# Issuing part of the score-bank mask matmuls one step earlier on the tensor engine in the eight-head attention layer

A Trainium2 kernel in raw Bass, reviewed for correctness before it was run.

## The reference

~~~python
import numpy as np
import jax
import jax.numpy as jnp
def _softmax(x, axis=-1):
    return jax.nn.softmax(x, axis=axis)
def _gelu(x):
    return jax.nn.gelu(x, approximate=True)
def _silu(x):
    return jax.nn.silu(x)
def _sigmoid(x):
    return jax.nn.sigmoid(x)
def _layernorm(x, axis=-1, eps=1e-05):
    m = jnp.mean(x, axis=axis, keepdims=True)
    v = jnp.var(x, axis=axis, keepdims=True)
    return (x - m) / jnp.sqrt(v + eps)
def _scatter_add(tgt, idx, src, axis=0):
    return tgt.at[idx].add(src)
def _segment_sum(src, seg, n):
    return jax.ops.segment_sum(src, seg, n)
kernel_name = 'mk_adj_preln_d4_adj_r2_1e66c8'
def setup_inputs(seed: int=0):
    np.random.seed(seed)
    _w = jnp.asarray
    def _rec_inputs():
        import jax
        import jax.numpy as jnp
        _gk = jax.random.key(seed)
        x = -7.109e-05 + 0.9999 * jax.random.normal(jax.random.fold_in(_gk, 1), (128, 64, 256), jnp.float32)
        _a = jax.random.bernoulli(jax.random.fold_in(_gk, 2), 0.0625, (128, 64, 64))
        adj = _a
        return (x, adj)
    x, adj = _rec_inputs()
    def _L0_gnn_setup():
        import jax, jax.numpy as jnp
        import numpy as np
        B, S, D, H = (1024, 64, 256, 8)
        HD = D // H
        SCALE = float(1.0 / np.sqrt(HD))
        def _static_masks():
            sq = np.arange(64)
            r = sq // 8
            f = sq % 8
            ri, rj = (r[:, None], r[None, :])
            fi, fj = (f[:, None], f[None, :])
            dr = np.abs(ri - rj)
            df = np.abs(fi - fj)
            eye = np.eye(64, dtype=bool)
            file_m = fi == fj
            rank_m = ri == rj
            diag_m = ri - fi == rj - fj
            adiag_m = ri + fi == rj + fj
            knight_m = (dr == 2) & (df == 1) | (dr == 1) & (df == 2) | eye
            king_m = (dr <= 1) & (df <= 1)
            return np.stack([file_m, rank_m, diag_m, adiag_m, knight_m, king_m])
        STATIC = jnp.asarray(_static_masks())
        EYE = jnp.eye(S, dtype=bool)
        key = jax.random.key(seed)
        ks = jax.random.split(key, 7)
        x = jax.random.normal(ks[0], (B, S, D), jnp.float32)
        ray_mask = jax.random.bernoulli(ks[1], 0.15, (B, S, S))
        attack_mask = jax.random.bernoulli(ks[2], 0.1, (B, S, S))
        s = 1.0 / np.sqrt(D)
        def lin(k):
            k1, k2 = jax.random.split(k)
            W = jax.random.uniform(k1, (D, D), jnp.float32, -s, s)
            b = jax.random.uniform(k2, (D,), jnp.float32, -s, s)
            return (W, b)
        Wq, bq = lin(ks[3])
        Wk, bk = lin(ks[4])
        Wv, bv = lin(ks[5])
        Wo, bo = lin(ks[6])
        return dict(x=x, ray_mask=ray_mask, attack_mask=attack_mask, Wq=Wq, bq=bq, Wk=Wk, bk=bk, Wv=Wv, bv=bv, Wo=Wo, bo=bo)
    _L0_gnn_all = _L0_gnn_setup()
    _L0_gnn_in = {k: v for k, v in _L0_gnn_all.items() if k in ('Wq', 'bq', 'Wk', 'bk', 'Wv', 'bv', 'Wo', 'bo')}
    del _L0_gnn_all
    def _L1_gnn_setup():
        import jax, jax.numpy as jnp
        import numpy as np
        QUERY_DIM = 256
        HEADS = 4
        DIM_HEAD = 64
        INNER = HEADS * DIM_HEAD
        B, N = (4, 1024)
        key = jax.random.key(seed)
        ks = jax.random.split(key, 6)
        s = 1.0 / np.sqrt(QUERY_DIM)
        x = jax.random.normal(ks[0], (B, N, QUERY_DIM), dtype=jnp.float32)
        adjacency_mask = jax.random.randint(ks[1], (B, N, N), 0, 2) > 0
        Wq = jax.random.normal(ks[2], (QUERY_DIM, INNER), dtype=jnp.float32) * s
        Wk = jax.random.normal(ks[3], (QUERY_DIM, INNER), dtype=jnp.float32) * s
        Wv = jax.random.normal(ks[4], (QUERY_DIM, INNER), dtype=jnp.float32) * s
        Wo = jax.random.normal(ks[5], (INNER, QUERY_DIM), dtype=jnp.float32) * (1.0 / np.sqrt(INNER))
        bo = jnp.zeros((QUERY_DIM,), dtype=jnp.float32)
        return {'x': x, 'adjacency_mask': adjacency_mask, 'Wq': Wq, 'Wk': Wk, 'Wv': Wv, 'Wo': Wo, 'bo': bo}
    _L1_gnn_all = _L1_gnn_setup()
    _L1_gnn_in = {k: v for k, v in _L1_gnn_all.items() if k in ('Wq', 'Wk', 'Wv', 'Wo', 'bo')}
    del _L1_gnn_all
    def _L2_gnn_setup():
        import jax, jax.numpy as jnp
        import numpy as np
        B, N, IN, OUT, H = (16, 512, 256, 256, 4)
        key = jax.random.key(seed)
        ks = jax.random.split(key, 10)
        s = 0.03
        return {'h': jax.random.normal(ks[0], (B, N, IN), jnp.float32), 'adj': jax.random.randint(ks[1], (B, N, N), 0, 2) > 0, 'W': jax.random.normal(ks[2], (H, OUT, IN), jnp.float32) * s, 'bW': jax.random.normal(ks[3], (H, OUT), jnp.float32) * s, 'attn': jax.random.normal(ks[4], (H, OUT, OUT), jnp.float32) * s, 'A_w': jax.random.normal(ks[5], (OUT, OUT * H), jnp.float32) * s, 'fc_w': jax.random.normal(ks[6], (OUT, IN), jnp.float32) * s, 'g1_w': jax.random.normal(ks[7], (OUT, OUT), jnp.float32) * s, 'g2_w': jax.random.normal(ks[8], (OUT, OUT), jnp.float32) * s, 'gbias': jax.random.normal(ks[9], (OUT,), jnp.float32) * s}
    _L2_gnn_all = _L2_gnn_setup()
    _L2_gnn_in = {k: v for k, v in _L2_gnn_all.items() if k in ('W', 'bW', 'attn', 'A_w', 'fc_w', 'g1_w', 'g2_w', 'gbias')}
    del _L2_gnn_all
    def _L3_gnn_setup():
        import jax, jax.numpy as jnp
        import numpy as np
        HEAD_NUM = 8
        THRESHOLD = 0.1
        NEG = -10000000000.0
        COS_EPS = 1e-08
        B, S, D = (8, 512, 256)
        D_OUT = 256
        key = jax.random.key(seed)
        ks = jax.random.split(key, 12)
        embs = jax.random.normal(ks[0], (B, S, D), dtype=jnp.float32)
        lengths = jax.random.randint(ks[1], (B,), S // 2, S + 1)
        pad = jnp.arange(S)[None, :] >= lengths[:, None]
        score_mask = pad[:, :, None] | pad[:, None, :]
        sc = 1.0 / np.sqrt(D)
        mk = lambda k, shp: jax.random.normal(k, shp, dtype=jnp.float32) * sc
        return {'embs': embs, 'score_mask': score_mask, 'map_w': mk(ks[2], (D, D)), 'map_b': jnp.zeros((D,), jnp.float32), 'q_w': mk(ks[3], (D, D)), 'q_b': jnp.zeros((D,), jnp.float32), 'k_w': mk(ks[4], (D, D)), 'k_b': jnp.zeros((D,), jnp.float32), 'gcn_map_w': mk(ks[5], (D_OUT, D)), 'gcn_map_b': jnp.zeros((D_OUT,), jnp.float32), 'gcn_W': jax.random.normal(ks[6], (D_OUT // HEAD_NUM, D_OUT // HEAD_NUM), dtype=jnp.float32) * (1.0 / np.sqrt(D_OUT // HEAD_NUM))}
    _L3_gnn_all = _L3_gnn_setup()
    _L3_gnn_in = {k: v for k, v in _L3_gnn_all.items() if k in ('map_w', 'map_b', 'q_w', 'q_b', 'k_w', 'k_b', 'gcn_map_w', 'gcn_map_b', 'gcn_W')}
    del _L3_gnn_all
    return {'x': x, 'adj': adj, 'L0_gnn_Wq': _L0_gnn_in['Wq'], 'L0_gnn_bq': _L0_gnn_in['bq'], 'L0_gnn_Wk': _L0_gnn_in['Wk'], 'L0_gnn_bk': _L0_gnn_in['bk'], 'L0_gnn_Wv': _L0_gnn_in['Wv'], 'L0_gnn_bv': _L0_gnn_in['bv'], 'L0_gnn_Wo': _L0_gnn_in['Wo'], 'L0_gnn_bo': _L0_gnn_in['bo'], 'L1_gnn_Wq': _L1_gnn_in['Wq'], 'L1_gnn_Wk': _L1_gnn_in['Wk'], 'L1_gnn_Wv': _L1_gnn_in['Wv'], 'L1_gnn_Wo': _L1_gnn_in['Wo'], 'L1_gnn_bo': _L1_gnn_in['bo'], 'L2_gnn_W': _L2_gnn_in['W'], 'L2_gnn_bW': _L2_gnn_in['bW'], 'L2_gnn_attn': _L2_gnn_in['attn'], 'L2_gnn_A_w': _L2_gnn_in['A_w'], 'L2_gnn_fc_w': _L2_gnn_in['fc_w'], 'L2_gnn_g1_w': _L2_gnn_in['g1_w'], 'L2_gnn_g2_w': _L2_gnn_in['g2_w'], 'L2_gnn_gbias': _L2_gnn_in['gbias'], 'L3_gnn_map_w': _L3_gnn_in['map_w'], 'L3_gnn_map_b': _L3_gnn_in['map_b'], 'L3_gnn_q_w': _L3_gnn_in['q_w'], 'L3_gnn_q_b': _L3_gnn_in['q_b'], 'L3_gnn_k_w': _L3_gnn_in['k_w'], 'L3_gnn_k_b': _L3_gnn_in['k_b'], 'L3_gnn_gcn_map_w': _L3_gnn_in['gcn_map_w'], 'L3_gnn_gcn_map_b': _L3_gnn_in['gcn_map_b'], 'L3_gnn_gcn_W': _L3_gnn_in['gcn_W']}
def reference(x, adj, L0_gnn_Wq, L0_gnn_bq, L0_gnn_Wk, L0_gnn_bk, L0_gnn_Wv, L0_gnn_bv, L0_gnn_Wo, L0_gnn_bo, L1_gnn_Wq, L1_gnn_Wk, L1_gnn_Wv, L1_gnn_Wo, L1_gnn_bo, L2_gnn_W, L2_gnn_bW, L2_gnn_attn, L2_gnn_A_w, L2_gnn_fc_w, L2_gnn_g1_w, L2_gnn_g2_w, L2_gnn_gbias, L3_gnn_map_w, L3_gnn_map_b, L3_gnn_q_w, L3_gnn_q_b, L3_gnn_k_w, L3_gnn_k_b, L3_gnn_gcn_map_w, L3_gnn_gcn_map_b, L3_gnn_gcn_W):
    import jax
    import jax.numpy as jnp
    def _L0_gnn_ref(x, ray_mask, attack_mask, Wq, bq, Wk, bk, Wv, bv, Wo, bo):
        import jax, jax.numpy as jnp
        import numpy as np
        B, S, D, H = (1024, 64, 256, 8)
        HD = D // H
        SCALE = float(1.0 / np.sqrt(HD))
        def _static_masks():
            sq = np.arange(64)
            r = sq // 8
            f = sq % 8
            ri, rj = (r[:, None], r[None, :])
            fi, fj = (f[:, None], f[None, :])
            dr = np.abs(ri - rj)
            df = np.abs(fi - fj)
            eye = np.eye(64, dtype=bool)
            file_m = fi == fj
            rank_m = ri == rj
            diag_m = ri - fi == rj - fj
            adiag_m = ri + fi == rj + fj
            knight_m = (dr == 2) & (df == 1) | (dr == 1) & (df == 2) | eye
            king_m = (dr <= 1) & (df <= 1)
            return np.stack([file_m, rank_m, diag_m, adiag_m, knight_m, king_m])
        STATIC = jnp.asarray(_static_masks())
        EYE = jnp.eye(S, dtype=bool)
        Bn = x.shape[0]
        def split_heads(t):
            return t.reshape(Bn, S, H, HD).transpose(0, 2, 1, 3)
        q = split_heads(x @ Wq.T + bq)
        k = split_heads(x @ Wk.T + bk)
        v = split_heads(x @ Wv.T + bv)
        scores = jnp.einsum('bhsd,bhtd->bhst', q, k) * SCALE
        mask = jnp.concatenate([jnp.broadcast_to(STATIC[None], (Bn, 6, S, S)), (ray_mask | EYE)[:, None], (attack_mask | EYE)[:, None]], axis=1)
        scores = jnp.where(mask, scores, jnp.float32(-1000000000.0))
        attn = jax.nn.softmax(scores, axis=-1)
        out = jnp.einsum('bhst,bhtd->bhsd', attn, v)
        out = out.transpose(0, 2, 1, 3).reshape(Bn, S, D)
        return out @ Wo.T + bo
    def _L1_gnn_ref(x, adjacency_mask, Wq, Wk, Wv, Wo, bo):
        import jax, jax.numpy as jnp
        import numpy as np
        QUERY_DIM = 256
        HEADS = 4
        DIM_HEAD = 64
        INNER = HEADS * DIM_HEAD
        B, N = (4, 1024)
        scale = DIM_HEAD ** (-0.5)
        def split_heads(t):
            b, n, _ = t.shape
            return t.reshape(b, n, HEADS, DIM_HEAD).transpose(0, 2, 1, 3)
        q = split_heads(x @ Wq)
        k = split_heads(x @ Wk)
        v = split_heads(x @ Wv)
        sim = jnp.einsum('bhid,bhjd->bhij', q, k) * scale
        neg = -jnp.finfo(sim.dtype).max
        sim = jnp.where(adjacency_mask[:, None, :, :], sim, neg)
        attn = jax.nn.softmax(sim, axis=-1)
        out = jnp.einsum('bhij,bhjd->bhid', attn, v)
        out = out.transpose(0, 2, 1, 3).reshape(x.shape[0], x.shape[1], INNER)
        return out @ Wo + bo
    def _L2_gnn_ref(h, adj, W, bW, attn, A_w, fc_w, g1_w, g2_w, gbias):
        import jax, jax.numpy as jnp
        import numpy as np
        B, N, IN, OUT, H = (16, 512, 256, 256, 4)
        Wh = jnp.einsum('bni,hoi->bhno', h, W) + bW[None, :, None, :]
        e = jnp.einsum('bhno,hop->bhnp', Wh, attn)
        scores = jnp.einsum('bhnp,bhmp->bhnm', e, Wh)
        A_mat = jnp.tanh(jnp.where(adj[:, None, :, :], scores, 0.0))
        hp = jax.nn.relu(jnp.einsum('bhnm,bhmo->bhno', A_mat, Wh))
        cat = jnp.transpose(hp, (0, 2, 1, 3)).reshape(hp.shape[0], hp.shape[2], -1)
        ha = cat @ A_w.T
        hf = h @ fc_w.T
        coeff = jax.nn.sigmoid(hf @ g1_w.T + ha @ g2_w.T + gbias)
        return hf * coeff + ha * (1.0 - coeff)
    def _L3_gnn_ref(embs, score_mask, map_w, map_b, q_w, q_b, k_w, k_b, gcn_map_w, gcn_map_b, gcn_W):
        import jax, jax.numpy as jnp
        import numpy as np
        HEAD_NUM = 8
        THRESHOLD = 0.1
        NEG = -10000000000.0
        COS_EPS = 1e-08
        B, S, D = (8, 512, 256)
        D_OUT = 256
        b, s, d = embs.shape
        h, dk = (HEAD_NUM, d // HEAD_NUM)
        sm = score_mask[:, None, :, :]
        keep = (~sm[..., 0:1]).astype(embs.dtype)
        m = embs @ map_w.T + map_b
        sem = m.reshape(b, s, h, dk).transpose(0, 2, 1, 3)
        norm = jnp.maximum(jnp.linalg.norm(sem, axis=-1, keepdims=True), COS_EPS)
        n = sem / norm
        cos = jnp.einsum('bhsd,bhtd->bhst', n, n)
        cos = cos * (~sm).astype(cos.dtype)
        cos_adj = (cos > THRESHOLD).astype(embs.dtype)
        q = (m @ q_w.T + q_b).reshape(b, s, h, dk).transpose(0, 2, 1, 3)
        k = (m @ k_w.T + k_b).reshape(b, s, h, dk).transpose(0, 2, 1, 3)
        scores = jnp.einsum('bhsd,bhtd->bhst', q, k) / jnp.sqrt(jnp.asarray(dk, embs.dtype))
        scores = jnp.where(sm, NEG, scores)
        p_attn = jax.nn.softmax(scores, axis=-1) * keep
        adj = cos_adj * p_attn
        hk = gcn_map_w.shape[0] // h
        sem_h = (embs @ gcn_map_w.T + gcn_map_b).reshape(b, s, h, hk).transpose(2, 0, 1, 3)
        adj_h = adj.transpose(1, 0, 2, 3)
        Ax = jnp.einsum('hbst,hbtd->hbsd', adj_h, sem_h)
        AxW = Ax @ gcn_W.T
        denom = adj_h.sum(-1, keepdims=True) + 1.0
        out = jax.nn.relu(AxW / denom)
        out = out.transpose(1, 2, 0, 3).reshape(b, s, h * hk)
        return out
    h = jnp.maximum(_layernorm(x, axis=-1), 0.0)
    x = x + _L0_gnn_ref(h, adj, adj, L0_gnn_Wq, L0_gnn_bq, L0_gnn_Wk, L0_gnn_bk, L0_gnn_Wv, L0_gnn_bv, L0_gnn_Wo, L0_gnn_bo)
    h = jnp.maximum(_layernorm(x, axis=-1), 0.0)
    x = x + _L1_gnn_ref(h, adj, L1_gnn_Wq, L1_gnn_Wk, L1_gnn_Wv, L1_gnn_Wo, L1_gnn_bo)
    h = jnp.maximum(_layernorm(x, axis=-1), 0.0)
    x = x + _L2_gnn_ref(h, adj, L2_gnn_W, L2_gnn_bW, L2_gnn_attn, L2_gnn_A_w, L2_gnn_fc_w, L2_gnn_g1_w, L2_gnn_g2_w, L2_gnn_gbias)
    h = jnp.maximum(_layernorm(x, axis=-1), 0.0)
    x = x + _L3_gnn_ref(h, adj, L3_gnn_map_w, L3_gnn_map_b, L3_gnn_q_w, L3_gnn_q_b, L3_gnn_k_w, L3_gnn_k_b, L3_gnn_gcn_map_w, L3_gnn_gcn_map_b, L3_gnn_gcn_W)
    return x
_drawn_inputs = setup_inputs
def setup_inputs(seed=0):
    import zlib
    import numpy as np
    out = dict(_drawn_inputs(seed))
    spreads = {'L1_gnn_bo': (0.0, 0.1),
     'L3_gnn_map_b': (0.0, 0.8),
     'L3_gnn_q_b': (0.0, 0.8),
     'L3_gnn_k_b': (0.0, 0.8),
     'L3_gnn_gcn_map_b': (0.0, 0.292)}
    factors = {'L0_gnn_Wq': 5.791,
     'L0_gnn_bq': 8.0,
     'L0_gnn_Wk': 5.698,
     'L0_gnn_bk': 8.0,
     'L0_gnn_bv': 2.733,
     'L2_gnn_g1_w': 3.398,
     'L2_gnn_g2_w': 3.06,
     'L2_gnn_gbias': 8.0,
     'L3_gnn_map_w': 5.15,
     'L3_gnn_q_w': 6.148,
     'L3_gnn_k_w': 6.115}
    for name, (base, spread) in spreads.items():
        noise = np.random.default_rng([zlib.crc32(name.encode()), seed]).standard_normal(out[name].shape)
        drawn = base * np.exp(spread * noise) if base else spread * noise
        out[name] = jnp.asarray(drawn.astype(out[name].dtype))
    for name, factor in factors.items():
        out[name] = (out[name] * factor).astype(out[name].dtype)
    return out
~~~

## The kernel before

This version passed the check below.

Parts that the change does not touch are left out, as marked.

~~~python
from contextlib import ExitStack
import math
import numpy as np
import concourse.bass as bass
from concourse import mybir
ALU = mybir.AluOpType
ACT = mybir.ActivationFunctionType
AX = mybir.AxisListType
F32 = mybir.dt.float32
F32R = mybir.dt.float32r
BF16 = mybir.dt.bfloat16
U8 = mybir.dt.uint8
P = 128
S = 64
D = 256
KC = D // P
PAIRS = 2
TOK = PAIRS * P
NB = TOK // S
BANK = 512
WARM = 10
MASKED = float(2.0 ** 100)
LN_EPS = 1e-5
LINE = 256
BASE = 160
ROWS = BASE % LINE
HELD_BY_ROWS = (BASE + 64) % LINE
MOVED_BY_ROWS = (BASE + 192) % LINE
HELD, MOVED = 0, 192
GROUPS = 32
AHEAD = 2
def tile(ctx, nc, name, shape, dtype=F32, at=HELD):
    n = math.prod(shape[1:])
    if n < P:
        return ctx.enter_context(nc.sbuf_tensor(name, shape, dtype))
    pad = at // mybir.dt.size(dtype)
    flat = ctx.enter_context(nc.sbuf_tensor(name, [shape[0], pad + n], dtype, align_bytes=LINE))[:, pad:pad + n]
# ... lines 38 to 91 left out
class Core:
    def __init__(self, nc, ctx, groups):
# ... lines 94 to 97 left out
        self.ps = ctx.enter_context(nc.psum_tensor("banks", [P, 8, BANK], F32))
        self.x_res = tile(ctx, nc, "x_res", [P, 2, PAIRS, D], F32)
        self.y = tile(ctx, nc, "y", [P, 2, PAIRS, D], F32)
    def named_signal(self, name, per_group=1):
        if name not in self.signals:
            self.signals[name] = Signal(self.ctx.enter_context(self.nc.semaphore(name)), per_group)
        assert self.signals[name].per_group == per_group, name
        return self.signals[name]
    def named_dma_signal(self, name):
        if name not in self.dma_signals:
            self.dma_signals[name] = [Signal(self.ctx.enter_context(self.nc.semaphore(f"{name}_{i}")), 8)
                                      for i in range(2)]
        return self.dma_signals[name]
    def once(self, name):
        if name not in self.counters:
            self.counters[name] = Once(self.ctx.enter_context(self.nc.semaphore(name)))
# ... lines 114 to 249 left out
class EarlyLoads:
    FIRST, LAST = 2, 5
    def __init__(self, core, name, loads):
        self.loaded, self.loads, self.all = core.once(name), loads, 16 * len(loads)
    def issue(self, sp, g):
        if g.reg is None and self.FIRST <= g.c <= self.LAST:
            for dst, src in self.loads[g.c - self.FIRST::self.LAST - self.FIRST + 1]:
                sp.dma_start(dst, src).then_inc(self.loaded.sem, 16)
# ... lines 258 to 261 left out
def attention_layer(core, ln, tag, x_dram, y_dram, adj, matrices, biases, heads, static_mask, weights, loaded_early,
                    early, products=None):
    nc, ps, groups = core.nc, core.ps, core.groups
    HD = D // heads
    HPC = P // HD
    NT = HPC // 2
    ROWS_OF_TILE = PAIRS * KC * 2
    BLOCKS = PAIRS * 2
    direct = heads == 8
    VW = HD if direct else HD + 1
    SCALE = float(HD) ** -0.5
    bq, bk, bv, bo = biases
    ctx = ExitStack()
    with ctx:
# ... lines 276 to 283 left out
        k = sb("k", [P, 2, KC, TOK], F32, MOVED)
        v = sb("v", [P, 2, PAIRS, 2, HPC, VW], F32, HELD if direct else MOVED)
        shifted = sb("shifted", [P, 2, NT, ROWS_OF_TILE, S])
        prob = sb("prob", [P, 2, NT, ROWS_OF_TILE, S])
        smax = sb("smax", [P, 2, NT, ROWS_OF_TILE])
        probT = sb("probT", [P, 2, NT, BLOCKS, P], F32, MOVED if direct else HELD)
        rz = sb("rz", [P, 2, NT, ROWS_OF_TILE])
        if direct:
            z = sb("z", [P, 2, NT, ROWS_OF_TILE])
            weighted = sb("weighted", [P, 2, NT, ROWS_OF_TILE, S])
            oT = sb("oT", [P, 2, KC, TOK])
        else:
# ... lines 296 to 303 left out
        allowed_ready = s("allowed_ready")
        mask_ready = s("mask_ready")
        q_in_psum, k_in_psum, v_in_psum = s("q_in_psum"), s("k_in_psum"), s("v_in_psum")
        q_ready = s("q_ready")
        k_ready = s("k_bd_act_ready")
        v_act_ready, v_dve_ready = s("v_act_ready"), s("v_dve_ready")
        sfx = f"_of_{NT}"
        scores_in_psum = s("scores_in_psum" + sfx, NT)
        smax_ready = s("smax_ready" + sfx, NT)
        shifted_ready = s("shifted_ready" + sfx, NT)
        prob_ready = s("prob_ready" + sfx, NT)
        probT_in_psum = s("probT_in_psum" + sfx, NT)
        probT_ready = s("probT_ready" + sfx, NT)
        o_in_psum, rz_ready, o_ready = s("o_in_psum"), s("rz_ready" + sfx, NT), s("o_ready")
        if direct:
            z_ready, weighted_ready = s("z_ready", NT), s("weighted_ready", NT)
        oT_in_psum, oT_hi_ready, oT_lo_ready = s("oT_in_psum"), s("oT_hi_ready"), s("oT_lo_ready")
        proj_in_psum, x_bo_ready, y_ready = s("proj_in_psum"), s("x_bo_ready"), s("y_ready")
        used = ln.used + ["x_res_loaded", "adj_loaded", "y_stored", "mask_ready", "q_in_psum",
                          "k_in_psum", "v_in_psum", "q_ready", "k_bd_act_ready",
                          "v_act_ready", "v_dve_ready", "oT_in_psum", "oT_hi_ready", "oT_lo_ready", "proj_in_psum", "y_ready"]
# ... lines 325 to 328 left out
        used += ["z_ready", "weighted_ready"] if direct else ["o_in_psum", "o_ready"]
        used += [n + sfx for n in ("scores_in_psum", "smax_ready", "shifted_ready", "prob_ready",
                                   "probT_in_psum", "probT_ready", "rz_ready")]
        B_HT = 0
        B_OT = 6 if direct else 0
        B_Q, B_K, B_V, B_PROJ = 1, 0 if direct else 2, 1, 3
        B_S, B_O = 2 if direct else 4, 6
        B_PT = [4, 5] if direct else [5]
        W = ROWS_OF_TILE // 2 * S
# ... lines 338 to 341 left out
        def of_tile(t):
            return ps[:, B_S + 2 * t:B_S + 2 * t + 2, 0:W].rearrange("q a (j t) -> q a j t", t=S)
        def heads_of_v(b, c):
            return ps[b * S:(b + 1) * S, B_V, :].rearrange("q (p n) -> q p n", p=PAIRS)[
# ... lines 346 to 353 left out
        def products_in(g, k):
            return products is not None and g.reg is None and g.c == groups + k
        block = ctx.enter_context(nc.Block())
        @block.sync
        def _(sp):
# ... lines 359 to 368 left out
            def step(g):
                gn = ln.group(g.back(-1))
                if g.reg is None and g.c == EarlyLoads.FIRST - 1:
                    after_dma(sp, y_stored, Group(None, -2))
                    after_dma(sp, y_stored, Group(None, -1))
                if gn is not None:
                    ln.load(sp, gn)
                if g.reg is None and g.c == EarlyLoads.FIRST:
                    sp.wait_ge(lo_split.sem, 4)
                early.issue(sp, g)
                if g.exists(groups):
                    after(sp, mask_ready, g.back(2), apart=core)
                    sp.dma_start(adj_u8[:, g.slot], adj[bass.ds(g.times(TOK), TOK), :]
                                 .rearrange("(p q) t -> q p t", q=P)).then_inc(adj_loaded[g.slot].sem, 16)
# ... lines 383 to 394 left out
        def _(pool):
# ... lines 396 to 401 left out
            def step(g):
                gn = ln.group(g)
                c2, e = g.back(2), g.back(3)
                if direct and e.exists(groups):
                    after(pool, oT_hi_ready, e)
                    known(pool, proj_in_psum, e.back(2))
                    nc.gpsimd.tensor_tensor(oT_lo[:, e.slot], oT[:, e.slot], oT_hi[:, e.slot],
                                            ALU.subtract).then_inc(oT_lo_ready.sem, 1)
                if gn is not None:
                    ln.root(pool, gn)
                if direct and c2.exists(groups):
                    for t in range(NT):
                        after(pool, rz_ready, c2, t + 1)
                        known(pool, probT_in_psum, c2.back(2), t + 1)
# ... lines 416 to 418 left out
                if g.exists(groups):
                    after_dma(pool, adj_loaded, g, apart=core)
                    (known if direct else after)(pool, scores_in_psum, g.back(2), apart=core)
                    if static_mask is None:
                        nc.gpsimd.tensor_scalar(mask[:, g.slot], adj_u8[:, g.slot], -1.0, MASKED,
                                                ALU.add, ALU.mult).then_inc(mask_ready.sem, 1)
                    else:
                        nc.gpsimd.tensor_scalar(allowed[:, g.slot], adj_u8[:, g.slot], -1.0, MASKED,
                                                ALU.add, ALU.mult).then_inc(allowed_ready.sem, 1)
                        after(pool, allowed_ready, g)
                        nc.gpsimd.tensor_tensor(mask[:, g.slot], allowed[:, g.slot],
                                                core.not_eye64[:].unsqueeze(1).to_broadcast([P, PAIRS, S]),
                                                ALU.mult).then_inc(mask_ready.sem, 1)
                r = g.back(2)
                if r.exists(groups):
# ... lines 434 to 440 left out
        def _(act):
# ... lines 442 to 462 left out
            def step(g):
# ... lines 464 to 482 left out
                def exponential(t):
                    after(act, shifted_ready, c2, t + 1)
                    known(act, weighted_ready if direct else probT_in_psum, c2.back(2), t + 1)
                    nc.scalar.activation(prob[:, c2.slot, t], shifted[:, c2.slot, t], ACT.Exp,
# ... lines 487 to 493 left out
                def evacuate_T(dst, bank, n):
# ... lines 495 to 499 left out
                    return last
                if not direct and c2.exists(groups):
                    exponential(0)
                if products_in(g, 1):
                    products.evacuate(act, (1,))
                if b1.exists(groups):
                    after(act, q_in_psum, b1)
                    known(act, scores_in_psum, b1.back(2))
                    evacuate_T(q, B_Q, 0).then_inc(q_ready.sem, 1)
                if direct and c2.exists(groups):
                    exponential(0)
                if b1.exists(groups):
                    after(act, k_in_psum, b1)
                    evacuate_T(k, B_K, 1).then_inc(k_ready.sem, 1)
                if direct and c2.exists(groups):
                    exponential(1)
                if gn is not None:
                    ln.apply(act, gn)
                if c2.exists(groups):
                    for t in range(NT):
                        after(act, probT_in_psum, c2, t + 1)
                        known(act, oT_in_psum if direct else o_in_psum, c2.back(2))
# ... lines 522 to 536 left out
        def _(dve):
# ... lines 538 to 560 left out
            def step(g):
                gn = ln.group(g)
                c2, b1, e = g.back(2), g.back(1), g.back(3)
                def softmax_shift(t):
# ... lines 565 to 569 left out
                    nc.vector.tensor_tensor(shifted[:, c2.slot, t].rearrange("q (a j) t -> q a j t", a=2), of_tile(t),
                                            top.unsqueeze(3).to_broadcast([P, 2, ROWS_OF_TILE // 2, S]),
                                            ALU.subtract).then_inc(shifted_ready.sem, 1)
                def split_oT():
                    after(dve, oT_hi_ready, e)
# ... lines 575 to 619 left out
                if b1.exists(groups):
# ... lines 621 to 624 left out
                    last.then_inc(v_dve_ready.sem, 1)
                if not direct and gn is not None:
                    known(dve, v_in_psum, gn.back(2))
                    ln.evacuate_lo(dve, gn, B_HT)
                if not direct and c2.exists(groups):
                    bank = ps[:, B_O:B_O + KC, 0:PAIRS * HPC * VW].rearrange("q c (p h e) -> q p c h e", p=PAIRS, e=VW)
                    after(dve, o_in_psum, c2)
                    nc.vector.reciprocal(rz[:, c2.slot, 0].rearrange("q (p c h) -> q p c h", p=PAIRS, c=KC),
                                         bank[:, :, :, :, HD]).then_inc(rz_ready.sem, 1)
                    after(dve, rz_ready, c2)
                    known(dve, oT_in_psum, c2.back(2))
                    r_of = rz[:, c2.slot, 0].rearrange("q (p c h) -> q p c h", p=PAIRS, c=KC)
                    for c in range(KC):
                        last = nc.vector.tensor_tensor(
                            o[:, c2.slot, :, c * P:(c + 1) * P].rearrange("q p (h e) -> q p h e", e=HD),
                            bank[:, :, c, :, 0:HD], r_of[:, :, c].unsqueeze(3).to_broadcast([P, PAIRS, HPC, HD]), ALU.mult)
                    last.then_inc(o_ready.sem, 1)
            run_steps(dve, step, groups, 3)
        @block.tensor
        def _(pe):
            pe.wait_ge(core.constants_ready.sem, 1)
            if first:
                for _ in range(WARM):
                    nc.tensor.matmul(ps[:, B_O, 0:P], core.ident, core.ident, start=True, stop=True)
                ln.transpose(pe, g0, B_HT)
            ident_bf = core.ident_bf
            halves_of_rows = (slice(0, S), slice(S, P))
            weights_waited = [0]
            def weight(n):
                return (w_hi[n], w_lo[n])
            def split_of(n):
                if n >= weights_waited[0]:
                    pe.wait_ge(lo_split.sem, n + 1)
                    weights_waited[0] = n + 1
            def project_T(n, src_hi, src_lo, bank):
                split_of(n)
                for oc in range(KC):
                    for c in range(KC):
                        last = mm3(nc, ps[:, bank, oc * TOK:(oc + 1) * TOK], weight(n), (src_hi, src_lo),
                                   c == 0, c == KC - 1,
                                   lambda w: w[:, c, oc * P:(oc + 1) * P], lambda a: a[:, c, :])
                return last
            def project(n, src_hi, src_lo, bank):
                split_of(n)
                for p in range(PAIRS):
                    for c in range(KC):
                        last = mm3(nc, ps[:, bank, p * D:(p + 1) * D], (src_hi, src_lo), weight(n),
                                   c == 0, c == KC - 1,
                                   lambda a: a[:, c, p * P:(p + 1) * P], lambda w: w[:, c, :])
                return last
            def step(g):
                gn = ln.group(g)
                c2, b1, e = g.back(2), g.back(1), g.back(3)
                def mask_bank(hp):
                    u, bank = c2.slot, B_S + hp
                    rows_of_mask = mask[:, u].unsqueeze(2).to_broadcast([P, PAIRS, KC, S])
                    for r in halves_of_rows:
                        out = ps[r, bank, 0:W]
                        if static_mask is None:
                            nc.tensor.matmul(out, ident_bf[:, r], rows_of_mask, start=True, stop=False, skip_group_check=True)
                            continue
                        fixed = static_mask[:].rearrange("q (h t) -> q h t", t=S)
                        both = hp + HPC < fixed.shape[1]
                        if both:
                            nc.tensor.matmul(out, ident_bf[:, r],
                                             fixed[:, hp::HPC].unsqueeze(1).to_broadcast([P, PAIRS, KC, S]),
                                             start=True, stop=False, skip_group_check=True)
                        else:
                            of_chunk = out.rearrange("q (p c t) -> q p c t", p=PAIRS, c=KC)
                            nc.tensor.matmul(of_chunk[:, :, 0], ident_bf[:, r],
                                             fixed[:, hp].unsqueeze(1).to_broadcast([P, PAIRS, S]),
                                             start=True, stop=False, skip_group_check=True)
                            nc.tensor.matmul(of_chunk[:, :, 1], ident_bf[:, r], mask[:, u],
                                             start=False, stop=False, skip_group_check=True)
                if c2.exists(groups):
                    u = c2.slot
                    (known if direct else after)(pe, mask_ready, c2)
                    known(pe, q_ready, c2)
                    (known if direct else after)(pe, k_ready, c2)
                    known(pe, probT_ready, c2.back(1))
                    if direct:
                        after(pe, y_ready, c2.back(2))
                    for hp in range(HPC):
                        mask_bank(hp)
                    for p in range(PAIRS):
                        for c in range(KC):
                            col = (p * KC + c) * S
                            for b in range(2):
                                toks = slice((2 * p + b) * S, (2 * p + b + 1) * S)
                                for hp in range(HPC):
                                    r = slice(hp * HD, (hp + 1) * HD)
                                    last = nc.tensor.matmul(ps[b * S:(b + 1) * S, B_S + hp, col:col + S],
                                                            q[r, u, c, toks], k[r, u, c, toks],
                                                            start=False, stop=True, skip_group_check=True)
                                    if (p, c, b) == (PAIRS - 1, KC - 1, 1) and hp % 2 == 1:
                                        last.then_inc(scores_in_psum.sem, 1)
                def transpose_o():
                    after(pe, o_ready, e)
                    known(pe, ln.hT_lo_ready, e.back(-2))
                    for c in range(KC):
                        for p in range(PAIRS):
                            last = nc.tensor.transpose(ps[:, B_OT, c * TOK + p * P:c * TOK + (p + 1) * P],
                                                       o[:, e.slot, p, c * P:(c + 1) * P], core.ident)
                    last.then_inc(oT_in_psum.sem, 1)
                def queries():
                    known(pe, ln.hT_hi_ready, b1)
                    after(pe, v_act_ready, b1.back(1))
                    after(pe, ln.hT_lo_ready, b1)
                    known(pe, v_dve_ready, b1.back(1))
                    project_T(0, ln.hT_hi[:, b1.slot], ln.hT_lo[:, b1.slot], B_Q).then_inc(q_in_psum.sem, 1)
                def keys():
                    known(pe, k_ready, b1.back(1))
                    project_T(1, ln.hT_hi[:, b1.slot], ln.hT_lo[:, b1.slot], B_K).then_inc(k_in_psum.sem, 1)
                def transpose_prob(src, ready, t):
                    after(pe, ready, c2, t + 1)
                    if NT == 1:
                        known(pe, probT_ready, c2.back(1), 1)
                    pr = src[:, c2.slot, t].rearrange("p h t -> p (h t)")
                    for j in range(BLOCKS):
                        last = nc.tensor.transpose(ps[:, B_PT[t], j * P:(j + 1) * P], pr[:, j * P:(j + 1) * P], core.ident)
                    last.then_inc(probT_in_psum.sem, 1)
                def project_out():
                    known(pe, oT_hi_ready, e)
                    known(pe, y_ready, e.back(1))
                    after(pe, oT_lo_ready, e)
                    if direct:
                        after(pe, shifted_ready, c2, 1)
                    project(3, oT_hi[:, e.slot], oT_lo[:, e.slot], B_PROJ).then_inc(proj_in_psum.sem, 1)
                def values():
                    after(pe, q_ready, b1)
                    project(2, ln.hT_hi[:, b1.slot], ln.hT_lo[:, b1.slot], B_V).then_inc(v_in_psum.sem, 1)
                if b1.exists(groups):
                    queries()
                if products_in(g, 1):
                    after(pe, k_ready, g.back(2))
                    products.multiply(pe, (0,), early)
                if not direct and e.exists(groups):
                    transpose_o()
                if products_in(g, 1):
                    after(pe, v_act_ready, g.back(2))
                    after(pe, v_dve_ready, g.back(2))
                    products.multiply(pe, (1,), early)
                if products_in(g, 2):
                    products.multiply(pe, (6, 7), early)
                if b1.exists(groups):
                    keys()
                if not direct and c2.exists(groups):
                    transpose_prob(prob, prob_ready, 0)
                if e.exists(groups):
                    project_out()
                if products_in(g, 1):
                    products.multiply(pe, (2, 3), early)
                if b1.exists(groups):
                    values()
                if direct and c2.exists(groups):
                    transpose_prob(weighted, weighted_ready, 0)
                if gn is not None:
                    if direct:
                        known(pe, ln.hT_lo_ready, gn.back(1))
                        after(pe, k_ready, b1)
                    else:
                        known(pe, oT_lo_ready, gn.back(3))
                    ln.transpose(pe, gn, B_HT)
                if direct and c2.exists(groups):
                    transpose_prob(weighted, weighted_ready, 1)
                if c2.exists(groups):
                    u = c2.slot
                    known(pe, v_act_ready, c2, apart=core)
                    known(pe, v_dve_ready, c2, apart=core)
                    if not direct:
                        after(pe, probT_ready, c2, apart=core)
                        known(pe, o_ready, c2.back(1), apart=core)
                        for p in range(PAIRS):
                            for hp in range(HPC):
                                col = (p * HPC + hp) * VW
                                for b in range(2):
                                    for c in range(KC):
                                        r = slice(c * S, (c + 1) * S)
                                        last = nc.tensor.matmul(
                                            ps[b * S:(b + 1) * S, B_O + c, col:col + VW],
                                            probT[r, u, 0, hp * PAIRS + p, b * S:(b + 1) * S],
                                            v[r, u, p, b, hp], start=True, stop=True, skip_group_check=True)
                        last.then_inc(o_in_psum.sem, 1)
                    else:
                        known(pe, oT_hi_ready, c2.back(1), apart=core)
                        for t in range(NT):
                            after(pe, probT_ready, c2, t + 1, apart=core)
                            for p in range(PAIRS):
                                for b in range(2):
                                    col = (2 * p + b) * S
                                    for hp in (2 * t, 2 * t + 1):
                                        for c in range(KC):
                                            r = slice(c * S, (c + 1) * S)
                                            last = nc.tensor.matmul(
                                                ps[hp * HD:(hp + 1) * HD, B_OT + c, col:col + S], v[r, u, p, b, hp],
                                                probT[r, u, t, (hp - 2 * t) * PAIRS + p, b * S:(b + 1) * S],
                                                start=True, stop=True, skip_group_check=True)
                        last.then_inc(oT_in_psum.sem, 1)
                if products_in(g, 1):
                    products.multiply(pe, (4, 5), early)
            run_steps(pe, step, groups, 3)
    core.end_layer(used)
def static_masks():
    sq = np.arange(S)
    r, f = sq // 8, sq % 8
    dr, df = np.abs(r[:, None] - r[None, :]), np.abs(f[:, None] - f[None, :])
    masks = np.stack([df == 0, dr == 0, r[:, None] - f[:, None] == r[None, :] - f[None, :],
                      r[:, None] + f[:, None] == r[None, :] + f[None, :],
                      (dr == 2) & (df == 1) | (dr == 1) & (df == 2) | np.eye(S, dtype=bool),
                      (dr <= 1) & (df <= 1)])
    bias = np.where(masks, 0.0, -MASKED).astype(np.float32)
    return np.tile(bias.transpose(1, 0, 2).reshape(S, -1), (2, 1))
def constants():
    eye = np.eye(S, dtype=np.float32)
    eye64 = np.tile(eye, (2, 1))
# ... lines 840 to 866 left out
class GatedGraphWeights:
    W_MAP, W_QT, W_KT, W_MAPT, W_GMAP = range(5)
# ... lines 869 to 883 left out
    def load(self, sp):
        HD = D // 8
# ... lines 886 to 894 left out
    B_SMALL = 4
    B_WIDE = ((0, 5), (1, 6), (3, 7))
# ... lines 897 to 939 left out
def gated_graph_layer(core, ln, x_dram, y_dram, adj, weights):
    nc, ps, groups = core.nc, core.ps, core.groups
    heads, HD = 8, D // 8
    HPC = P // HD
    VW = HD + 1
    NT = PAIRS
    SCALE = float(HD) ** -0.5
    THRESHOLD = 0.1
    ctx = ExitStack()
    with ctx:
# ... lines 950 to 957 left out
        nT = sb("nT", [P, 2, KC, TOK])
        v = sb("v", [P, 2, PAIRS, 2, HPC, VW], F32, MOVED)
        m = sb("m", [P, 2, PAIRS * heads, HD])
        m_sq = sb("m_sq", [P, 2, PAIRS * heads, HD])
# ... lines 962 to 965 left out
        part16, part8, part4, part2 = [sb(f"part{w}", [P, 2, PAIRS * heads, w]) for w in (16, 8, 4, 2)]
        shifted = sb("shifted", [P, 2, NT, heads, S])
        prob = sb("prob", [P, 2, NT, heads, S])
        linked = sb("linked", [P, 2, NT, heads, S])
        smax = sb("smax", [P, 2, NT, heads])
        PH = PAIRS * HPC
        z, den, r_den, factor = [sb(n, [P, 2, KC, PH]) for n in ("z", "den", "r_den", "factor")]
        linkedT = sb("linkedT", [P, 2, NT, 2 * PAIRS, P])
        t = sb("t", [P, 2, PAIRS, D])
        x_res, y = core.x_res, core.y
        s, d = core.named_signal, core.named_dma_signal
        x_res_loaded, adj_loaded, y_stored = d("x_res_loaded"), d("adj_loaded"), d("y_stored")
        mask_ready, keep_ready = s("mask_ready"), s("keep_ready")
        q_in_psum, k_in_psum, sem_in_psum, m_in_psum = s("q_in_psum"), s("k_in_psum"), s("v_in_psum"), s("m_in_psum")
        q_ready, m_ready, m_sq_ready = s("q_ready"), s("m_ready"), s("m_sq_ready")
# ... lines 981 to 986 left out
        smax_ready = s("smax_ready_of_2", 2)
        shifted_ready = s("shifted_ready_of_2", 2)
        prob_ready = s("prob_ready_of_2", 2)
        z_ready = s("z_ready", 2)
# ... lines 991 to 995 left out
        o_in_psum, t_ready, y_ready = s("o_in_psum"), s("o_ready"), s("y_ready")
        used = ln.used + ["x_res_loaded", "adj_loaded", "y_stored", "mask_ready", "keep_ready", "q_in_psum", "k_in_psum",
                          "v_in_psum", "m_in_psum", "q_ready", "m_ready", "m_sq_ready", "norm_parts", "norm_sq_ready", "norm_cl_ready",
                          "r_norm_ready", "n_ready", "nT_in_psum", "nT_ready", "k_bd_act_ready",
# ... lines 1000 to 1002 left out
        B_HT = B_NT = B_K = 0
        B_M = B_SEM = 1
        B_S, B_Q, B_O = 2, 2, 6
        W = HPC * S
        preset = core.once("setup_preset_l3")
        def of_tile(i, cols):
            banks = slice(B_S + 2 * i, B_S + 2 * i + 2)
            return ps[:, banks, cols].rearrange("q a (j t) -> q a j t", t=S)
        def by_bank(a):
# ... lines 1012 to 1014 left out
        def _(sp):
            def step(g):
                gn = ln.group(g.back(-1))
                if g.reg is None and g.c == EarlyLoads.FIRST - 1:
                    after_dma(sp, y_stored, Group(None, -2))
                    after_dma(sp, y_stored, Group(None, -1))
                if gn is not None:
                    ln.load(sp, gn)
                if g.exists(groups):
                    after(sp, mask_ready, g.back(2), apart=core)
                    sp.dma_start(adj_u8[:, g.slot], adj[bass.ds(g.times(TOK), TOK), :]
                                 .rearrange("(p q) t -> q p t", q=P)).then_inc(adj_loaded[g.slot].sem, 16)
# ... lines 1027 to 1038 left out
        def _(pool):
            nc.gpsimd.memset(v[:, :, :, :, :, HD:VW], 1.0).then_inc(preset.sem, 1)
            pool.wait_ge(core.constants_ready.sem, 1)
            def step(g):
# ... lines 1043 to 1067 left out
                if c2.exists(groups):
                    after(pool, mask_ready, c2, apart=core)
                    known(pool, factor_steps, c2.back(2), apart=core)
                    nc.gpsimd.tensor_scalar(keep[:, c2.slot], mask[:, c2.slot, :, 0], 1.0 / MASKED, 1.0, ALU.mult,
                                            ALU.add).then_inc(keep_ready.sem, 1)
                if g.exists(groups):
# ... lines 1074 to 1076 left out
                    nc.gpsimd.tensor_scalar(mask[:, g.slot], adj_u8[:, g.slot], -MASKED, None,
                                            ALU.mult).then_inc(mask_ready.sem, 1)
                if b1.exists(groups):
                    u = b1.slot
# ... lines 1081 to 1095 left out
        def _(act):
            act.wait_ge(core.constants_ready.sem, 1)
            act.wait_ge(weights.made.sem, weights.MADE)
            def step(g):
                gn = ln.group(g)
                c2, b1 = g.back(2), g.back(1)
                def exponentials(i):
                    after(act, shifted_ready, c2, i + 1)
                    known(act, linked_ready, c2.back(2), i + 1)
                    known(act, z_ready, c2.back(2), i + 1)
# ... lines 1106 to 1141 left out
        def _(dve):
            dve.wait_ge(core.constants_ready.sem, 1)
            dve.wait_ge(weights.made.sem, weights.MADE)
            def step(g):
                gn = ln.group(g)
                c2, b1, e = g.back(2), g.back(1), g.back(3)
                def softmax_shift(i):
# ... lines 1149 to 1154 left out
                    nc.vector.tensor_tensor(by_bank(shifted[:, u, i]), of_tile(i, slice(0, W)),
                                            smax[:, u, i].rearrange("q (a j) -> q a j", a=2).unsqueeze(3).to_broadcast(
                                                [P, 2, HPC, S]), ALU.subtract).then_inc(shifted_ready.sem, 1)
                def link(i):
                    u = c2.slot
# ... lines 1160 to 1165 left out
                def gate_output():
                    u = e.slot
                    o = ps[:, B_O:B_O + KC, 0:PH * VW].rearrange("q c (h e) -> q c h e", e=VW)
                    keep_of_heads = keep[:, u].unsqueeze(1).unsqueeze(3).to_broadcast([P, KC, PAIRS, HPC])
                    of_pairs = lambda a: a[:, u].rearrange("q c (p h) -> q c p h", p=PAIRS)
                    after(dve, keep_ready, e)
# ... lines 1172 to 1179 left out
                    for c in range(KC):
                        last = nc.vector.scalar_tensor_tensor(
                            out=t[:, u, :, c * P:(c + 1) * P].rearrange("q p (h e) -> q p h e", e=HD),
                            in0=o[:, c, :, 0:HD].rearrange("q (p h) e -> q p h e", p=PAIRS), scalar=0.0,
                            in1=factor[:, u, c].rearrange("q (p h) -> q p h", p=PAIRS).unsqueeze(3).to_broadcast([P, PAIRS, HPC, HD]),
                            op0=ALU.max, op1=ALU.mult)
                    last.then_inc(t_ready.sem, 1)
                def sum_of_prob(i):
                    after(dve, prob_ready, c2, i + 1)
                    known(dve, factor_steps, c2.back(2))
                    of_heads = z[:, c2.slot].rearrange("q c (p i h) -> q i h p c", p=PAIRS, i=NT)[:, i]
                    nc.vector.reduce_sum(of_heads, prob[:, c2.slot, i].rearrange("q (h p c) t -> q h p c t", p=PAIRS, c=KC),
                                         AX.X).then_inc(z_ready.sem, 1)
# ... lines 1193 to 1214 left out
                if b1.exists(groups):
                    u = b1.slot
                    if b1.reg is None and b1.c == 0:
                        dve.wait_ge(preset.sem, 1)
                    after(dve, sem_in_psum, b1)
                    known(dve, o_in_psum, b1.back(2))
                    for bb in range(2):
                        for c in range(KC):
                            r, cols = slice(bb * S, (bb + 1) * S), slice(c * P, (c + 1) * P)
                            last = nc.vector.tensor_tensor(
# ... lines 1225 to 1227 left out
                                sem_bias[r, cols].rearrange("q (h e) -> q h e", e=HD).unsqueeze(1).to_broadcast(
                                    [S, PAIRS, HPC, HD]), ALU.add)
                    last.then_inc(sem_ready.sem, 1)
                if gn is not None:
# ... lines 1232 to 1235 left out
        def _(pe):
# ... lines 1237 to 1252 left out
            def by_head(first_col, stationary, moving, start, u, in_psum):
                for p in range(PAIRS):
                    for c in range(KC):
                        for bb in range(2):
                            toks = slice((2 * p + bb) * S, (2 * p + bb + 1) * S)
                            col = first_col + (p * KC + c) * S
                            for hp in range(HPC):
                                r = slice(hp * HD, (hp + 1) * HD)
                                last = nc.tensor.matmul(ps[bb * S:(bb + 1) * S, B_S + hp, col:col + S],
                                                        stationary[r, u, c, toks], moving[r, u, c, toks],
                                                        start=start, stop=True, skip_group_check=True)
                                if (p, c, bb) == (PAIRS - 1, KC - 1, 1) and hp % 2 == 1:
                                    last.then_inc(in_psum.sem, 1)
            def scores(c2):
# ... lines 1267 to 1342 left out
class GraphAttentionWeights:
    def __init__(self, core, ctx, w):
        nc = core.nc
        H, CH, WC = 4, 4 * KC, 4 * D + 4
        PITCH = 4 * D + S
# ... lines 1348 to 1400 left out
def graph_attention_layer(core, ln, x_dram, y_dram, adjT, weights, loaded_early, next_weights):
    nc, ps, groups = core.nc, core.ps, core.groups
    H = 4
    CH = H * KC
    WC = H * D + H
    UNITS = ((0, 0, 512), (1, 0, 512), (0, 512, 256), (0, 768, WC - 768), (1, 512, 256), (1, 768, WC - 768))
    graph_attention_setup(core, weights, loaded_early, next_weights)
    ctx = ExitStack()
    with ctx:
# ... lines 1410 to 1448 left out
        B_HT = B_YT = 0
        B_G, B_WH, B_HF = (1, 2, 3, 1), (2, 3, 1, 2, 3, 1), 2
        B_GATE, B_S = 3, 4
        B_HP, B_HA = ((5, 6), (4, 7)), (7, 5)
        HEADS_OF_POOL, HEADS_OF_DVE = slice(0, 2), slice(2, H)
# ... lines 1454 to 1771 left out
def graph_attention_setup(core, weights, loaded_early, next_weights):
    nc, ps, w = core.nc, core.ps, weights.w
    H = 4
    CH = H * KC
    HD = H * D
# ... lines 1777 to 1781 left out
    with ExitStack() as ctx:
# ... lines 1783 to 1790 left out
        B_V = 7
# ... lines 1792 to 1869 left out
def build(nc, a, out):
    hidden = [nc.dram_tensor(f"hidden_{i}", (GROUPS * TOK, D), F32, kind="Internal").ap() for i in range(3)]
# ... lines 1872 to 1897 left out
def layout(t):
    n = {k: np.ascontiguousarray(v) for k, v in t.items()}
    T = lambda w: np.ascontiguousarray(w.T)
# ... lines 1901 to 1921 left out
def kernel(**inputs):
# ... lines 1923 to 1926 left out
    a = {k: nc.dram_tensor(k, v.shape, mybir.dt.from_np(v.dtype), kind="ExternalInput").ap()
         for k, v in arrays.items()}
    out = nc.dram_tensor("out", (GROUPS * TOK, D), F32, kind="ExternalOutput").ap()
# ... lines 1930 to 1933 left out
~~~

## The change

In the eight-head layer every score bank is first filled with the mask by an identity matmul, and the q·k matmuls then accumulate onto it. The change takes the first two of the four banks, whose masks come from the constant board masks, and fills them at the end of the previous step. There the tensor engine would otherwise wait for the transposed probabilities to be evacuated. The next step then starts with only two banks left to mask, so the scores and the softmax that follows them begin sooner. The four-head layer keeps its order, because `EARLY_MASKS` is 0 when `NT` is 1.

~~~diff
--- before.py
+++ after.py
@@ -674,10 +674,11 @@
                 return last
             def step(g):
                 gn = ln.group(g)
                 c2, b1, e = g.back(2), g.back(1), g.back(3)
-                def mask_bank(hp):
-                    u, bank = c2.slot, B_S + hp
+                EARLY_MASKS = 2 if NT == 2 else 0
+                def mask_bank(of, hp):
+                    u, bank = of.slot, B_S + hp
                     rows_of_mask = mask[:, u].unsqueeze(2).to_broadcast([P, PAIRS, KC, S])
                     for r in halves_of_rows:
                         out = ps[r, bank, 0:W]
                         if static_mask is None:
@@ -703,10 +704,10 @@
                     (known if direct else after)(pe, k_ready, c2)
                     known(pe, probT_ready, c2.back(1))
                     if direct:
                         after(pe, y_ready, c2.back(2))
-                    for hp in range(HPC):
-                        mask_bank(hp)
+                    for hp in range(EARLY_MASKS, HPC):
+                        mask_bank(c2, hp)
                     for p in range(PAIRS):
                         for c in range(KC):
                             col = (p * KC + c) * S
                             for b in range(2):
@@ -786,8 +787,13 @@
                         known(pe, oT_lo_ready, gn.back(3))
                     ln.transpose(pe, gn, B_HT)
                 if direct and c2.exists(groups):
                     transpose_prob(weighted, weighted_ready, 1)
+                if EARLY_MASKS and b1.exists(groups):
+                    known(pe, shifted_ready, c2, 1)
+                    known(pe, mask_ready, b1)
+                    for hp in range(EARLY_MASKS):
+                        mask_bank(b1, hp)
                 if c2.exists(groups):
                     u = c2.slot
                     known(pe, v_act_ready, c2, apart=core)
                     known(pe, v_dve_ready, c2, apart=core)
~~~

## The check

The check is the build for the chip, then a run in the instruction-level simulator with its race detector on. The run must end, and the outputs must be finite and agree with the reference within bounds. The ways it can end:

A. it passes
B. a data race: two accesses to the same memory (SBUF, PSUM or DRAM) that nothing orders, a PSUM bank conflict among them
C. a semaphore race: a wait that different increments can meet, or an increment or clear that is not ordered with a wait and can change what the wait sees
D. deadlock or hang: instructions wait on each other for ever, whether the build finds the cycle, the simulator stops, or the run times out
E. NaN or inf turns up in an output or on the way
F. wrong values: finite, but they differ from the reference by more than the check allows
G. a read of memory that was never written or still holds another tile's data, or an access out of bounds
H. the build refuses the kernel: no space, an operand or instruction that the hardware rules do not allow, or a check of the builder such as low-precision accumulation
I. the chip stops the program with an error

## The review, before the run

**Bank map.** In the layer with `direct` set, HD=32, HPC=4, NT=2 and W=256.
- Bank 0 holds HT and K; bank 1 holds Q and V.
- Banks 2–5 hold the scores (`B_S + hp`).
- Bank 3 also holds the output projection (`B_PROJ` = 3).
- Banks 4 and 5 also hold the transposed probabilities; banks 6 and 7 hold oT.

The early masks use hp=0 and 1, so they write banks 2 and 3.

**Bank 3, the least trusted place.** The PE order in step g is:
1. scores(g-2)
2. queries and keys
3. `project_out()` for e=g-3, which writes all 512 columns of bank 3
4. values
5. `transpose_prob(..., 0)`, `ln.transpose`, `transpose_prob(..., 1)`
6. the new early masks for g-1
7. the probability-times-v matmuls

The reader of the projection is the residual add that signals `y_ready` for e. Before the change, the next write to bank 3 was the mask of step g+1. It sat behind `after(pe, y_ready, c2.back(2))`, and in that step c2.back(2) is (g-1)-2 = g-3, exactly this projection.

The early `mask_bank(b1, 1)` now writes columns 0–255 of bank 3 with `start=True`, on both partition halves. Those are the p=0 half of the projection. This happens one step ahead of that wait.

The two new lines name only `shifted_ready` and `mask_ready`. The last `y_ready` wait the PE has passed in step g is for g-4, one group too old.

**Could another wait cover it?** The latest ones before the early masks are `weighted_ready` (c2, 2) and the waits inside `ln.transpose`. The first leads through `rz_ready` to DVE. It would cover the residual add only if that add stands before the second reciprocal in DVE's hidden order.

The old code argues against this. It marks implied orders with `known` throughout, yet used a real `after` for `y_ready` at the start of the following step, later than all of these waits. So the order was not implied there, and it cannot be implied at an earlier point.

The Trainium skill's PSUM page says a PE write and another engine's read of one bank and quadrant must be kept apart by software. Here they even share bytes. The pair recurs for each g with both e and b1 live, g=3 to 32.

**Bank 2 and the score reads of bank 3.** `shifted_ready` (c2, 1) covers tile 0's reads of banks 2 and 3. It holds through the `after` in `project_out`, or through `weighted_ready` at g=2, where e does not exist. Safe.

**Mask source.** For hp=0 and 1, `both` is true (4<6 and 5<6), so only `fixed` is read; `mask[:, u]` is not used. Even if it were, pool makes mask(g-1) before weighted(g-2). At g=1, `ln.transpose` appears to cover the constant's readiness, though those lines are hidden.

**Accumulation flags.** The start matmuls clear and set bits in banks 2 and 3. The writes between them and the scores go to banks 4 to 7 only, so the scores accumulate on the mask. Safe.

**Coverage of trips.** Group 0 is masked early in step 1 and group 31 in step 32; each is scored one step later. `range(EARLY_MASKS, HPC)` covers hp=2 and 3. No bank is missed or masked twice.

**Semaphores.** No increment was added or moved. `scores_in_psum` still gets NT=2 per group. No new cycle of waits appears.

**Four-head layer.** `EARLY_MASKS` is 0 there, so all masks stay in place and the order is as before.

**Shapes and numerics.** The operands and dtypes of the matmuls are unchanged.

**Way to pass.** It passes only if a hidden line orders the residual add of e before `weighted_ready` (c2, 2) or before the transpose of gn. The early block needs `after(pe, y_ready, e)`, or should be limited to bank 2.

Chances: A 16%, B 73%, C 2%, D 2%, E 1%, F 4%, G 1%, H 1%, I 0%.

Forecast: B.

## The result

The version failed with a data race.

~~~text
PsumBankConflict: PSUM bank conflict (core 0): PE WRITE(banks) and the earlier DVE READ(banks) both use PSUM bank 3, partitions 0-31, and nothing orders them: the earlier instruction is DVE instruction #55 and engine PE is only synchronized with DVE instructions through #54. Two engines may not access one 2048-byte PSUM bank within the same 32-partition quadrant at the same time, reads included and whether or not their bytes overlap (here partitions 0-127 on DVE and 0-63 on PE): the bank is one single-ported RAM per partition and the hardware does not arbitrate. On trn2 the NEFF runs to completion and NRT reports TRAINIUM_NC_ERROR_TYPE_PSUM_COLLISION (NRT_EXEC_COMPLETED_WITH_ERR, code 1004), a colliding read can return corrupted data and a colliding Activation or DVE write is mostly dropped; measured for every pairing of a PE write, an Activation read or write and a DVE read or write in one block, clean across quadrants and across banks. Order the two with a semaphore wait, or put them on different banks. (neuron-cc's scheduler fences such pairs, in a pass concourse does not run; Tile serializes the accesses to each PSUM bank.)
Prior Instruction I-808 : DVE TensorTensor wait:S[proj_in_psum]>=1 out=[dt.float32@y_set:[[1024, 128], [1, 512]]] in=[dt.float32@banks_set+1536:[[4096, 128], [1, 512]], dt.float32@l0_x_bo_set:[[1024, 128], [1, 512]]] op=AluOpType.add  update:S[y_ready]++1
Current Instruction I-1439 :  PE Matmult out=[dt.float32@banks_set+1536:[[4096, 64], [1, 256]]] in=[dt.bfloat16@static_mask_set+64:[[384, 128], [0, 2], [256, 2], [1, 64]], dt.bfloat16@ident_bf_set:[[128, 128], [1, 64]]] start_tensor_calc=True stop_tensor_calc=False tile_size=(128, 64) tile_position=(0, 0) 
~~~

## The repair

A later version passed the same check. Against the failing version:

~~~diff
--- before.py
+++ after.py
@@ -697,20 +697,18 @@
                                              start=True, stop=False, skip_group_check=True)
                             nc.tensor.matmul(of_chunk[:, :, 1], ident_bf[:, r], mask[:, u],
                                              start=False, stop=False, skip_group_check=True)
                 if c2.exists(groups):
                     u = c2.slot
                     (known if direct else after)(pe, mask_ready, c2)
                     known(pe, q_ready, c2)
                     (known if direct else after)(pe, k_ready, c2)
                     known(pe, probT_ready, c2.back(1))
-                    if direct:
-                        after(pe, y_ready, c2.back(2))
                     for hp in range(EARLY_MASKS, HPC):
                         mask_bank(c2, hp)
                     for p in range(PAIRS):
                         for c in range(KC):
                             col = (p * KC + c) * S
                             for b in range(2):
                                 toks = slice((2 * p + b) * S, (2 * p + b + 1) * S)
                                 for hp in range(HPC):
                                     r = slice(hp * HD, (hp + 1) * HD)
@@ -785,18 +783,19 @@
                         after(pe, k_ready, b1)
                     else:
                         known(pe, oT_lo_ready, gn.back(3))
                     ln.transpose(pe, gn, B_HT)
                 if direct and c2.exists(groups):
                     transpose_prob(weighted, weighted_ready, 1)
                 if EARLY_MASKS and b1.exists(groups):
                     known(pe, shifted_ready, c2, 1)
                     known(pe, mask_ready, b1)
+                    after(pe, y_ready, e)
                     for hp in range(EARLY_MASKS):
                         mask_bank(b1, hp)
                 if c2.exists(groups):
                     u = c2.slot
                     known(pe, v_act_ready, c2, apart=core)
                     known(pe, v_dve_ready, c2, apart=core)
                     if not direct:
                         after(pe, probT_ready, c2, apart=core)
                         known(pe, o_ready, c2.back(1), apart=core)
~~~

## Which parts matter

Each of these was run through the same check:

- only the part of the repair at lines 706 to 707 (from `if direct:`) of the failing version: failed with a data race, as before
- only the part of the repair at lines 794 to 794 (from `for hp in range(EARLY_MASKS):`) of the failing version: passed the check

## Why

**The fault.** The eight-head layer uses PSUM bank 3 for two things. `B_PROJ` is 3, so `project(3, ..., B_PROJ)` writes the output projection of group e there. `B_S` is 2, so `mask_bank(..., 1)` writes the mask of the second score bank there. DVE reads the projection out of the bank, adds it to `x_bo`, and signals `y_ready`.

Before the change, the next mask in bank 3 came in step g+1, behind `after(pe, y_ready, c2.back(2))`. There c2 is (g+1)-2, so c2.back(2) is g-3, which is the group projected in step g. The wait and the hazard matched.

The change moves the masks with hp=0 and hp=1 to the end of step g, but the `y_ready` wait stays at the start of step g+1. The new block names only `shifted_ready` and `mask_ready`, and both through `known`. The last explicit `y_ready` wait that PE has passed in step g is for g-4, one group too old.

**The message.** The DVE instruction reads `banks_set+1536`. With 512 floats per bank that is the start of bank 3, all 512 columns on 128 partitions. It carries `update:S[y_ready]++1`.

Its wait is `S[proj_in_psum]>=1`, and it uses slot 0 of `y`. This fits the first projection, group 0, made in step 3, the first step in which `e = g.back(3)` exists.

The PE instruction writes 256 columns at the same offset with `start_tensor_calc=True`. Its moving operand starts at `static_mask_set+64` with step 256. That is `fixed[:, hp::HPC]` for hp=1, and the output on 64 partitions is the first entry of `halves_of_rows`. It is therefore the early mask of bank 3, and the first place after the projection where such a mask now stands is the end of the same step.

PE was ordered after DVE instructions through #54, and the read is #55. The waits that PE has passed when it reaches this mask thus stop one DVE instruction short of the residual add. Which instruction #54 is cannot be seen.

**The repair.** The line that matters is `after(pe, y_ready, e)`, placed before the early `mask_bank(b1, hp)` loop. Added alone, the version passed. It is a real cure: PE waits for the signal that the reading instruction itself raises, and the write follows that wait in PE's program order.

The other part removes `after(pe, y_ready, c2.back(2))` at the start of the step. Applied alone it failed with a data race as before. It only tidies up. A step with live c2 follows a step whose b1 was the same group, and that step's early block has already waited for the same `y_ready` group. The whole repair, with this removal in it, passed the check.

**Not settled.** Limiting the early masks to bank 2 would also avoid the bank in question, but this was not run. How much of the gained overlap the added wait gives back is not shown.

## On a chip

It could do harm on a chip: the Trainium skill's PSUM page says the hardware does not arbitrate a PE write against a VectorE read in one bank and quadrant, that the run then ends with status 1004, and that colliding reads mostly return wrong data. By the code, the mask also overwrites columns 0–255 of the projection, so if it lands before the residual add reads them, mask values enter `y` with no overlap in time needed. No chip run is shown, and whether the two meet depends on timing.

## The review in hindsight

The review was right in letter, place and remedy. The deciding step was to turn the group offsets into numbers: the old wait in step g+1 is for "(g-1)-2 = g-3, exactly this projection", while in step g the last `y_ready` wait passed is "for g-4, one group too old". That showed the write had moved ahead of its guard.

It also asked whether another wait could cover the read. It found that the chain through `rz_ready` would do so only if the residual add stood early enough in DVE's order, which could not be seen. It then reasoned from the old code's use of `after` rather than `known`. That is an inference from convention, not a proof, because an `after` may be redundant; the 16% left for A reflects this. The tool message closed the point: PE was synchronized through #54 and the read was #55.

Its proposed `after(pe, y_ready, e)` is the line that passed when added alone.

## What to carry to other kernels

When an instruction moves to an earlier step, list every wait that stood before it at its old place and recompute which group each wait named, relative to the new step. In a PSUM bank that serves two purposes, check that the next writer is ordered after the reader's completion, even when the moved matmul takes its operands from constants. Waits on other signals may reach almost far enough: here the order stopped one DVE instruction short, and one wait on the reader's own semaphore was enough to pass the check.
